# A change to a kernel

A Trainium2 kernel in Tile for eight cores. Each change is traced through the code before it is run; then its result is given, and at the end why.

## The inputs

From the reference program:

~~~python
kernel_name = 'mk_recurrent_d1_jaxref_r8_84aeb4'
~~~

The reference program's inputs, by name, type and shape, before any split over the cores:

~~~text
L0_attn_hidden_states: bfloat16 [4, 512, 512]
L0_attn_W_in: bfloat16 [2048, 512]
L0_attn_conv_w: bfloat16 [1024, 4]
L0_attn_conv_b: bfloat16 [1024]
L0_attn_Wx: bfloat16 [64, 1024]
L0_attn_dt_ln_w: bfloat16 [32]
L0_attn_b_ln_w: bfloat16 [16]
L0_attn_c_ln_w: bfloat16 [16]
L0_attn_Wdt: bfloat16 [1024, 32]
L0_attn_dt_bias: bfloat16 [1024]
L0_attn_A: bfloat16 [1024, 16]
L0_attn_D_param: bfloat16 [1024]
L0_attn_W_out: bfloat16 [512, 1024]
L0_ffn_w_gate: bfloat16 [1376, 512]
L0_ffn_w_up: bfloat16 [1376, 512]
L0_ffn_w_down: bfloat16 [512, 1376]
~~~

## The kernel

This version passes the check below.

~~~python
from concourse import mybir
import concourse.bass as bass
from concourse.libnrt import CoreAddress, get_dma_mask_from_physical
from concourse.replica_groups import logical_to_physical_core_id
AF = mybir.ActivationFunctionType
ALU = mybir.AluOpType
AX = mybir.AxisListType
BF = mybir.dt.bfloat16
F32 = mybir.dt.float32
POOL = mybir.EngineType.Pool
ACT = mybir.EngineType.Activation
G8 = [list(range(8))]
T = 512
H = 512
N = 16
R = 32
DJ = 4
IT = 6
CHUNKS = [(0, 128), (128, 256), (384, 128)]
UGS = [(0, 128), (128, 256), (384, 128)]
EXP_SET = "natural_log_exp_and_others"
SILU_SET = "silu_and_others"
def input_shard_spec():
    return {
        "L0_attn_hidden_states": (("core_a", "core_b"), None, None),
        "L0_attn_conv_w": ("hbm", None),
        "L0_attn_conv_b": ("hbm",),
        "L0_attn_Wx": (None, "hbm"),
        "L0_attn_Wdt": ("hbm", None),
        "L0_attn_dt_bias": ("hbm",),
        "L0_attn_A": ("hbm", None),
        "L0_attn_D_param": ("hbm",),
        "L0_attn_W_out": (None, "hbm"),
        "L0_ffn_w_gate": ("hbm", None),
        "L0_ffn_w_up": ("hbm", None),
        "L0_ffn_w_down": (None, "hbm"),
    }
def _route(arm, r):
    core = arm.logical - arm.logical % 8 + r
    phys = logical_to_physical_core_id(core, arm.node_id_4)
    dst = CoreAddress.from_physical(phys)
    mask = get_dma_mask_from_physical(arm.pa.phys, phys)
    return dict(pid=dst.pnc, routing_id=dst.rid, dma_engine_mask=mask)
def _incs(arm, src, dst):
    base = arm.logical - arm.logical % 8
    a = logical_to_physical_core_id(base + src, arm.node_id_4)
    b = logical_to_physical_core_id(base + dst, arm.node_id_4)
    return bin(get_dma_mask_from_physical(a, b)).count("1")
def kernel(tc, ins, outs):
    nc = tc.nc
    out = outs[0]
    g = {k.replace("L0_attn_", "").replace("L0_ffn_", ""): v for k, v in ins.items()}
    x_d = g["hidden_states"]
    NC_ = len(CHUNKS)
    with (
        tc.sbuf_pool(name="const", bufs=1) as cp,
        tc.sbuf_pool(name="work", bufs=2) as wp,
        tc.sbuf_pool(name="alias", bufs=1) as ap_,
        tc.sbuf_pool(name="hq", bufs=3) as hq,
        tc.psum_pool(name="psb", bufs=1) as psb,
        tc.psum_pool(name="psm", bufs=3) as psm,
        tc.psum_pool(name="psy", bufs=1) as psy,
        tc.tile_pool(name="dram", bufs=1, space=bass.MemoryType.DRAM) as dp,
        tc.manual_schedule(engines={ACT}),
    ):
        def C(shape, dt, name):
            return cp.tile(shape, dt, name=name)
        x_sb = ap_.tile([128, 4, H], BF, name="x_sb", tag="a1")
        xv = x_d[0, :, :].rearrange("(b p) h -> p b h", p=128)
        nc.scalar.dma_start(out=x_sb[:, 0, :], in_=xv[:, 0, :])
        convw_b = C([128, 4, 4], BF, "convw_b")
        nc.scalar.dma_start(out=convw_b[:], in_=g["conv_w"][:, :].rearrange("(j p) n -> p j n", p=128))
        nc.scalar.dma_start(out=x_sb[:, 1, :], in_=xv[:, 1, :])
        nc.scalar.dma_start(out=x_sb[:, 2, :], in_=xv[:, 2, :])
        nc.scalar.preload_act_table_set(EXP_SET)
        nc.scalar.dma_start(out=x_sb[:, 3, :], in_=xv[:, 3, :])
        def vec4(name, w):
            t = C([128, 4, w], BF, name + "_sb")
            nc.sync.dma_start(out=t[:], in_=g[name][:, :].rearrange("(j p) n -> p j n", p=128))
            return t
        pid = nc.sync.partition_id()
        p = nc.sync.snap(pid % 2)
        wuT = ap_.tile([128, 4, 512], BF, name="wuT", tag="a2")
        wgT = C([128, 4, 512], BF, "wgT")
        wxT = C([128, 4, 64], BF, "wxT")
        woT = C([128, 4, 512], BF, "woT")
        fgT = C([128, 4, 688], BF, "fgT")
        fuT = C([128, 4, 688], BF, "fuT")
        fdT = C([128, IT, 512], BF, "fdT")
        Win = g["W_in"]
        nc.sync.dma_start_transpose(out=wuT[:], in_=Win[bass.ds(p * 512, 512), :])
        nc.sync.dma_start_transpose(out=wxT[:], in_=g["Wx"][:, :])
        rows = C([1, 512], BF, "rows")
        nc.sync.dma_start(out=rows[:], in_=g["conv_b"][:].rearrange("(o n) -> o n", o=1))
        wdt_b = vec4("Wdt", R)
        wdtT = C([33, 4, 128], BF, "wdtT")
        nc.sync.dma_start(out=wdtT[32:33, :, :], in_=g["dt_bias"][:].rearrange("(o j n) -> o j n", o=1, j=4))
        lnw = C([128, 64], BF, "lnw")
        for nm, o, w in (("dt_ln_w", 0, 32), ("b_ln_w", 32, 16), ("c_ln_w", 48, 16)):
            nc.sync.dma_start(
                out=lnw[:, o:o + w],
                in_=g[nm][:].rearrange("(o n) -> o n", o=1).to_broadcast([128, w]))
        A_b = vec4("A", N)
        D_b = C([128, 4], BF, "D_b")
        nc.sync.dma_start(out=D_b[:], in_=g["D_param"][:].rearrange("(j p) -> p j", p=128))
        xo = C([128, 4, 256], BF, "xo")
        ident = C([128, 128], BF, "ident")
        nc.gpsimd.memset(ident[:], 0.0)
        nc.gpsimd.affine_select(
            out=ident[:], in_=ident[:], compare_op=ALU.not_equal, fill=1.0, base=0,
            pattern=[[-1, 128]], channel_multiplier=1)
        eps5 = C([128, 1], F32, "eps5")
        nc.gpsimd.memset(eps5[:], 1e-5)
        eps6 = C([128, 1], F32, "eps6")
        nc.gpsimd.memset(eps6[:], 1e-6)
        c40 = C([128, 1], F32, "c40")
        nc.gpsimd.memset(c40[:], 40.0)
        mhalf = C([128, 8], F32, "mhalf")
        nc.gpsimd.memset(mhalf[:], -0.5)
        rinv = C([128, 3], F32, "rinv")
        nc.gpsimd.memset(rinv[:], 1.0 / 16)
        nc.gpsimd.memset(rinv[:, 0:1], 1.0 / 32)
        ones = C([1, 512], BF, "ones")
        nc.gpsimd.memset(ones[:], 1.0)
        uraw = C([128, 4, 3 + T], BF, "uraw")
        nc.gpsimd.memset(uraw[:, :, 0:3], 0.0)
        NA = 6
        LA = 4
        idx16 = C([128, 64, N], BF, "idx16")
        a_bufs = []
        for i in range(NA):
            t = C([128, 1024], F32, f"abuf{i}")
            tl = CHUNKS[0][1]
            nc.gpsimd.memset(t[:].rearrange("p (n t) -> p n t", t=tl)[:, :, 0:1], 0.0)
            a_bufs.append(t)
        zcol = C([128, 8], F32, "zcol")
        last_memset = nc.gpsimd.memset(zcol[:], 0.0)
        gath = C([128, 8, 4, 256], BF, "gath")
        cw_f = C([128, 4, 4], F32, "cw_f")
        dconv = ap_.tile([128, 4, 4, 128], BF, name="dconv", tag="a3")
        dD = C([128, 4, 128], BF, "dD")
        A_f = C([128, 4, N], F32, "A_f")
        D_f = C([128, 4], F32, "D_f")
        xnT = C([128, 4, T], BF, "xnT")
        st = C([128, 4, 6], F32, "st")
        mv = C([128, 4, 2], F32, "mv")
        rs = C([128, 4], F32, "rs")
        xn = x_sb
        u = C([128, 4, T], BF, "u")
        gs = C([128, 4, T], BF, "gs")
        fga = C([128, IT, T], BF, "fga")
        delta = C([128, 4, T], BF, "delta")
        diagA = C([128, 4, 64, N], BF, "diagA")
        diagB = C([128, 4, 64, N], BF, "diagB")
        duT = C([128, 4, 512], BF, "duT")
        Cbc = C([128, N, T], BF, "Cbc")
        ssm_s = C([128, 4, 64], F32, "ssm_s")
        ssm_r = C([128, 4, 64], F32, "ssm_r")
        s_r = C([128, 4, 256], BF, "s_r")
        f_r = C([128, 4, 256], BF, "f_r")
        gsil = C([128, 4, 256], BF, "gsil")
        act = fga
        p0 = C([128, 4, N], BF, "p0")
        a0 = C([128, 4, N], F32, "a0")
        ct_d = dp.tile([N, T], BF, name="ct_d")
        def ln_a(b, act=True):
            nc.vector.bn_stats(st[:, b, :], x_sb[:, b, :])
            nc.vector.bn_aggr(mv[:, b, :], st[:, b, :])
            if not act:
                nc.vector.tensor_scalar(rs[:, b:b + 1], mv[:, b, 1:2], 1e-5, None, ALU.add)
                nc.gpsimd.tensor_tensor(rs[:, b:b + 1], rs[:, b:b + 1], mhalf[:, 0:1], ALU.pow)
                return
            nc.scalar.activation(rs[:, b:b + 1], mv[:, b, 1:2], AF.Ln, bias=eps5[:])
            nc.scalar.activation(rs[:, b:b + 1], rs[:, b:b + 1], AF.Exp, scale=-0.5)
        lst = {}
        def ln_x(b):
            nc.vector.tensor_scalar(
                xn[:, b, :], x_sb[:, b, :], mv[:, b, 0:1], rs[:, b:b + 1],
                ALU.subtract, ALU.mult)
        def ln_t(b):
            pt = psm.tile([128, 4, 128], BF, name="pt", tag="mm")
            for k in range(4):
                nc.tensor.transpose(pt[:, k, :], xn[:, b, k * 128:(k + 1) * 128], ident[:])
            lst[b] = pt
        def ln_e(b, act=False):
            (nc.scalar.copy if act else nc.vector.tensor_copy)(xnT[:, :, b * 128:(b + 1) * 128], lst[b][:])
        pbt = [psb.tile([128, 512], F32, name=f"pbt{i}", tag=f"pbt{i}") for i in range(4)]
        tgl = [0]
        def u_mm(t0, tl, j0):
            w = 4 if tl == 128 else 2
            k = tgl[0] % 4
            tgl[0] += 1
            pu = pbt[k][:].rearrange("p (w t) -> p w t", w=w)
            for jj in range(w):
                j = j0 + jj
                for k in range(4):
                    nc.tensor.matmul(pu[:, jj, 0:tl], wuT[:, k, j * 128:(j + 1) * 128],
                                     xnT[:, k, t0:t0 + tl], start=k == 0, stop=k == 3)
            lst["u", j0] = pu
        def u_ev(t0, tl, j0, act=False):
            w = 4 if tl == 128 else 2
            (nc.scalar.copy if act else nc.vector.tensor_copy)(uraw[:, j0:j0 + w, 3 + t0:3 + t0 + tl], lst["u", j0][:, :, 0:tl])
        def c_mm(t0, tl, j0):
            w = 4 if tl == 128 else 2
            k = tgl[0] % 4
            tgl[0] += 1
            pc = pbt[k][:].rearrange("p (w t) -> p w t", w=w)
            for jj in range(w):
                j = j0 + jj
                for k in range(4):
                    nc.tensor.matmul(pc[:, jj, 0:tl], dconv[:, j, k, :],
                                     uraw[:, j, t0 + k:t0 + k + tl], start=k == 0, stop=False)
                nc.tensor.matmul(pc[:, jj, 0:tl], rows[0:1, j * 128:(j + 1) * 128],
                                 ones[:, 0:tl], start=False, stop=True)
            nc.scalar.activation(u[:, j0:j0 + w, t0:t0 + tl], pc[:, :, 0:tl], AF.Silu)
        def silu_exp(dst, src, w):
            e = wp.tile([128, 512], F32, name="e", tag="zt")[:].rearrange("p (w t) -> p w t", w=w)
            nc.scalar.activation(e, src, AF.Exp, scale=-1.0)
            nc.scalar.activation(e, e, AF.Ln, bias=1.0)
            nc.scalar.activation(e, e, AF.Exp, scale=-1.0)
            return e
        fst = {}
        lazy = {}
        def fsb():
            if "f" not in lazy:
                lazy["f"] = ap_.tile([128, 2, 4, 256], BF, name="f_sb", tag="a2")
            return lazy["f"]
        def ssb():
            if "s" not in lazy:
                lazy["s"] = ap_.tile([128, 2, 4, 256], BF, name="s_sb", tag="a3")
            return lazy["s"]
        def u2_mm(t0, js):
            if js == 0:
                fst[0] = psm.tile([128, 4, 128], F32, name="pu2", tag="mm")
            for j in range(2 * js, 2 * js + 2):
                for k in range(4):
                    nc.tensor.matmul(fst[0][:, j, :], wuT[:, k, j * 128:(j + 1) * 128],
                                     xnT[:, k, t0:t0 + 128], start=k == 0, stop=k == 3)
        def u2_ev(t0):
            nc.scalar.copy(uraw[:, :, 3 + t0:3 + t0 + 128], fst[0][:])
        def conv2_mm(t0, js):
            if js == 0:
                lst["pc2"] = psm.tile([128, 4, 128], F32, name="pc2", tag="mm")
            for j in range(2 * js, 2 * js + 2):
                for k in range(4):
                    nc.tensor.matmul(lst["pc2"][:, j, :], dconv[:, j, k, :],
                                     uraw[:, j, t0 + k:t0 + k + 128], start=k == 0, stop=False)
                nc.tensor.matmul(lst["pc2"][:, j, :], rows[0:1, j * 128:(j + 1) * 128],
                                 ones[:, 0:128], start=False, stop=True)
        def conv2_ev(t0):
            e = wp.tile([128, 512], F32, name="e", tag="zt")[:].rearrange("p (w t) -> p w t", w=4)
            pc = lst["pc2"]
            nc.scalar.activation(e, pc[:], AF.Exp, scale=-1.0)
            nc.scalar.copy(u[:, :, t0:t0 + 128], pc[:])
            nc.scalar.activation(e, e, AF.Ln, bias=1.0)
            sg = wp.tile([128, 4, 128], BF, name="sg", tag="du")
            nc.scalar.activation(sg[:], e, AF.Exp, scale=-1.0)
            lst["e"] = sg
        def conv2_mul(t0):
            nc.vector.tensor_mul(u[:, :, t0:t0 + 128], u[:, :, t0:t0 + 128], lst["e"][:])
        def ssm_pe(t0, tl):
            nb = tl // 128
            pss = psm.tile([128, 4, 64], F32, name="pss", tag="mm")
            for bb in range(nb):
                for j in range(4):
                    nc.tensor.matmul(pss[:, bb, :], u[:, j, t0 + bb * 128:t0 + (bb + 1) * 128],
                                     wxT[:, j, :], start=j == 0, stop=j == 3)
            lst["ssm"] = pss
        def ssm_cp(t0, tl):
            b0, nb = t0 // 128, tl // 128
            nc.vector.tensor_copy(ssm_s[:, b0:b0 + nb, :], lst["ssm"][:, 0:nb, :])
        def ssm_mm(t0, tl):
            ssm_pe(t0, tl)
            ssm_cp(t0, tl)
        def gate_mm(j, h):
            if h == 0:
                fst[0] = psm.tile([128, T], F32, name="pg", tag="mm")
            for k in range(2 * h, 2 * h + 2):
                nc.tensor.matmul(fst[0][:], wgT[:, k, j * 128:(j + 1) * 128], xnT[:, k, :], start=k == 0, stop=k == 3)
        def gate_ev(j):
            nc.scalar.copy(gs[:, j, :], fst[0][:])
        nst = {}
        def norm_1(c):
            t0, tl = CHUNKS[c]
            b0, nb = t0 // 128, tl // 128
            sm = wp.tile([128, nb, 64], F32, name="sm", tag=f"sm{nb}")
            nc.vector.tensor_add(sm[:], ssm_s[:, b0:b0 + nb, :], ssm_r[:, b0:b0 + nb, :])
            sq = wp.tile([128, nb, 64], F32, name="sq", tag=f"sq{nb}")
            nc.vector.tensor_mul(sq[:], sm[:], sm[:])
            ss = wp.tile([128, nb, 3], F32, name="ss", tag=f"ss{nb}")
            nc.vector.reduce_sum(ss[:, :, 0:1], sq[:, :, 0:32], axis=AX.X)
            nc.vector.reduce_sum(ss[:, :, 1:3], sq[:, :, 32:64].rearrange("p b (g n) -> p b g n", g=2), axis=AX.X)
            nc.vector.tensor_mul(ss[:], ss[:], rinv[:].rearrange("p (o g) -> p o g", o=1).to_broadcast([128, nb, 3]))
            sw = wp.tile([128, nb, 64], F32, name="sw", tag=f"sw{nb}")
            nc.vector.tensor_mul(sw[:], sm[:], lnw[:].rearrange("p (o g) -> p o g", o=1).to_broadcast([128, nb, 64]))
            nbt = wp.tile([128, nb, 96], BF, name="nb", tag=f"nb{nb}")
            nc.gpsimd.memset(nbt[:, :, 32:64], 1.0)
            nst[c] = [ss, sw, nbt]
        def norm_2(c):
            ss = nst[c][0]
            if c <= 1:
                nc.gpsimd.tensor_scalar(ss[:], ss[:], 1e-6, None, ALU.add)
                nc.gpsimd.tensor_tensor(ss[:].rearrange("p b g -> p (b g)"), ss[:].rearrange("p b g -> p (b g)"),
                                        mhalf[:, 0:3 * (2 if c == 1 else 1)], ALU.pow)
                return
            nc.scalar.activation(ss[:], ss[:], AF.Ln, bias=eps6[:])
            nc.scalar.activation(ss[:], ss[:], AF.Exp, scale=-0.5)
        def norm_3(c):
            t0, tl = CHUNKS[c]
            nb = tl // 128
            rr, sw, nbt = nst[c]
            nc.vector.tensor_mul(nbt[:, :, 0:32], sw[:, :, 0:32], rr[:, :, 0:1].to_broadcast([128, nb, 32]))
            nc.vector.tensor_mul(nbt[:, :, 64:96].rearrange("p b (g n) -> p b g n", g=2),
                                 sw[:, :, 32:64].rearrange("p b (g n) -> p b g n", g=2),
                                 rr[:, :, 1:3].rearrange("p b (g o) -> p b g o", o=1).to_broadcast([128, nb, 2, 16]))
            ptn = psm.tile([96, nb, 128], BF, name="ptn", tag="mm")
            for bb in range(nb):
                nc.tensor.transpose(ptn[:, bb, :], nbt[:, bb, :], ident[:])
            nst[c] = (nbt, ptn)
        def norm_4(c):
            t0, tl = CHUNKS[c]
            nb = tl // 128
            nbt, ptn = nst[c]
            smT = wp.tile([96, tl], BF, name="smT", tag=f"smT{nb}")
            nc.vector.tensor_copy(smT[:], ptn[:].rearrange("p b t -> p (b t)"))
            nc.sync.dma_start(out=ct_d[:, t0:t0 + tl], in_=smT[80:96, :])
            for h in range(2):
                nc.sync.dma_start(
                    out=Cbc[:, h * 8:h * 8 + 8, t0:t0 + tl],
                    in_=ct_d[h * 8:h * 8 + 8, t0:t0 + tl].rearrange("(o n) t -> o n t", o=1).to_broadcast([128, 8, tl]))
            nst[c] = (nbt, smT)
        def mk_diag(c, bb):
            t0, tl = CHUNKS[c]
            nbt, _ = nst[c]
            (nc.gpsimd if (c, bb) == (1, 0) else nc.vector).tensor_tensor(
                diagB[:, t0 // 128 + bb, :, :], idx16[:],
                nbt[:, bb, 64:80].rearrange("p (o n) -> p o n", o=1).to_broadcast([128, 64, N]),
                ALU.mult)
        zst = {}
        y2 = ap_.tile([128, 4, T], BF, name="y2", tag="a1")
        def nb_z(c, j0):
            t0, tl = CHUNKS[c]
            w = 2 if c == 0 else 512 // tl
            _, smT = nst[c]
            pz = psm.tile([128, w, tl], F32, name="pz", tag="mm")
            for jj in range(w):
                nc.tensor.matmul(pz[:, jj, :], wdtT[:, j0 + jj, :], smT[0:33, :], start=True, stop=True)
            zt = wp.tile([128, 512], F32, name="zt", tag="zt")[:, 0:w * tl].rearrange("p (w t) -> p w t", w=w)
            if c == 0:
                nc.vector.tensor_scalar(zt, pz[:], 40.0, None, ALU.min)
            else:
                nc.scalar.activation(zt, pz[:], AF.Relu, scale=-1.0, bias=c40[:])
                nc.scalar.copy(delta[:, j0:j0 + w, t0:t0 + tl], pz[:])
            zst[c, j0] = (pz, zt)
        def nb_sp(c, j0):
            pz, zt = zst[c, j0]
            if c == 0:
                nc.scalar.activation(zt, zt, AF.Exp)
            else:
                nc.scalar.activation(zt, zt, AF.Exp, scale=-1.0, bias=c40[:])
            if c == 0:
                nc.scalar.activation(zt, zt, AF.Ln, bias=1.0)
            else:
                sp = wp.tile([128, 512], BF, name="sp", tag="du")[:].rearrange("p (w t) -> p w t", w=zt.shape[1])
                nc.scalar.activation(sp, zt, AF.Ln, bias=1.0)
                zst[c, j0] = (pz, sp)
        def nb_du(c, j0):
            t0, tl = CHUNKS[c]
            w = 2 if c == 0 else 512 // tl
            js = slice(j0, j0 + w)
            pz, zt = zst[c, j0]
            dl = delta[:, js, t0:t0 + tl]
            nc.vector.tensor_tensor(dl, zt, pz[:] if c == 0 else dl, ALU.max)
            du = wp.tile([128, 512], BF, name="du", tag="du")[:, 0:w * tl].rearrange("p (w t) -> p w t", w=w)
            nc.vector.tensor_mul(du, delta[:, js, t0:t0 + tl], u[:, js, t0:t0 + tl])
            zst[c, j0] = du
        def nb_T(c, j0):
            t0, tl = CHUNKS[c]
            w, nb = (2 if c == 0 else 512 // tl), tl // 128
            du = zst[c, j0]
            ptd = psm.tile([128, nb, w, 128], BF, name="ptd", tag="mm")
            for b2 in range(nb):
                for jj in range(w):
                    nc.tensor.transpose(ptd[:, b2, jj, :], du[:, jj, b2 * 128:(b2 + 1) * 128], ident[:])
            zst[c, j0] = ptd
        def nb_ev(c, j0):
            t0, tl = CHUNKS[c]
            b0, w, nb = t0 // 128, (2 if c == 0 else 512 // tl), tl // 128
            ptd = zst[c, j0]
            nc.scalar.copy(duT[:, b0:b0 + nb, j0 * 128:(j0 + w) * 128],
                           ptd[:].rearrange("p b j t -> p b (j t)"))
        def a0_mul(c):
            t0, tl = CHUNKS[c]
            nc.vector.tensor_tensor(a0[:], A_f[:], delta[:, :, t0:t0 + 1].to_broadcast([128, 4, N]), ALU.mult)
        def a0_exp(c):
            nc.scalar.activation(a0[:], a0[:], AF.Exp)
        lay = [CHUNKS[0][1]] * NA
        pyt = psy.tile([128, 512], F32, name="pyt")
        order = [(c, j, gr) for c, (t0, tl) in enumerate(CHUNKS) for j in range(4) for gr in range(N * tl // 1024)]
        ngrp = len(order)
        first = {c: order.index((c, 0, 0)) for c in range(NC_)}
        first[NC_] = ngrp
        pbs, hs, qs = {}, {}, {}
        def gparams(gi):
            c, j, gr = order[gi]
            t0, tl = CHUNKS[c]
            G = 1024 // tl
            return c, j, gr, t0, tl, G, gr * G
        def g_exps(gi):
            c, j, gr, t0, tl, G, n0 = gparams(gi)
            k = gi % NA
            at = a_bufs[k][:].rearrange("p (n t) -> p n t", t=tl)
            if lay[k] < tl:
                lay[k] = tl
            if lay[k] != tl:
                lay[k] = tl
                nc.scalar.activation(at[:, :, 0:1], zcol[:, 0:G].rearrange("p (g o) -> p g o", o=1), AF.Copy)
            if c == 0 and gi != 4:
                for hf in range(2):
                    pe = psm.tile([128, G // 2, tl], F32, name="pe", tag="mm")
                    for i in range(G // 2):
                        for rr in (0, 64):
                            nc.tensor.matmul(pe[rr:rr + 64, i, :], diagA[rr:rr + 64, j, :, n0 + hf * G // 2 + i],
                                             delta[rr:rr + 64, j, t0:t0 + tl], start=True, stop=True)
                    nc.scalar.activation(at[:, hf * G // 2:(hf + 1) * G // 2, 1:tl], pe[:, :, 1:tl], AF.Exp)
                return
            for i in range(G):
                nc.scalar.activation(at[:, i, 1:tl], delta[:, j, t0 + 1:t0 + tl], AF.Exp,
                                     scale=A_f[:, j, n0 + i:n0 + i + 1])
        r0s, scs = {}, {}
        SYNC = mybir.DependencyInfo(mybir.DependencyClass.Sync, mybir.DependencyReason.DATA)
        def b_half(sg, r):
            c, j, gr, t0, tl, G, n0 = gparams(sg // 2)
            b0, nb, per = t0 // 128, tl // 128, G // 2
            ns = n0 + (sg % 2) * per
            pv = pbt[sg % 4][:].rearrange("p (n b r t) -> p n b r t", n=per, b=nb, r=2)
            for bb in range(nb):
                mm = nc.tensor.matmul(
                    pv[:, :, bb, r, :],
                    duT[64 * r:64 * r + 64, b0 + bb, j * 128:(j + 1) * 128],
                    diagB[64 * r:64 * r + 64, b0 + bb, :, ns:ns + per].rearrange("p t n -> p n t"),
                    start=True, stop=True)
                if r == 1 and bb == 0:
                    tc.add_manual_dep(mm.ins, scs[sg - 2].ins.name, SYNC, reason="bank order")
                yield
            if r == 0:
                r0s[sg] = mm
            elif c > 0:
                pv = pbt[sg % 4][:].rearrange("p (n t) -> p n t", n=per)
                nc.tensor.matmul(pv[:, :, 0], ident[:], p0[:, j, ns:ns + per],
                                 start=False, stop=True, skip_group_check=True)
        def b_step(sg):
            gens = []
            if sg + 3 < 2 * ngrp:
                gens.append(b_half(sg + 3, 0))
            if sg + 1 < 2 * ngrp:
                gens.append(b_half(sg + 1, 1))
            while gens:
                gens = [x for x in gens if next(x, 0) is None]
        def b_prologue():
            def go(sg, r):
                for _ in b_half(sg, r):
                    pass
            def tick(k):
                t = nc.vector.tensor_copy(mv[:, k, 0:1], mv[:, 3, 0:1])
                tc.add_manual_dep(t.ins, r0s[k].ins.name, SYNC, reason="bank order")
                scs[k - 2] = t
            go(0, 0)
            tick(0)
            go(1, 0)
            tick(1)
            go(0, 1)
            go(2, 0)
        def g_scan(gi, half):
            c, j, gr, t0, tl, G, n0 = gparams(gi)
            sg, hg = 2 * gi + half, G // 2
            if half == 0:
                hs[gi] = hq.tile([128, G, tl], BF, name="h", tag="h")
            sc = nc.vector.tensor_tensor_scan(
                hs[gi][:, half * hg:half * hg + hg, :].rearrange("p n t -> p (n t)"),
                a_bufs[gi % NA][:, half * 512:half * 512 + 512],
                pbt[sg % 4][:], 0.0, ALU.mult, ALU.add)
            scs[sg] = sc
            if sg + 2 in r0s:
                tc.add_manual_dep(sc.ins, r0s[sg + 2].ins.name, SYNC, reason="bank order")
        def g_carry(gi):
            c, j, gr, t0, tl, G, n0 = gparams(gi)
            if c + 1 < NC_:
                nc.gpsimd.tensor_copy(p0[:, j, n0:n0 + G], hs[gi][:, :, tl - 1])
        def g_q(gi, eng):
            c, j, gr, t0, tl, G, n0 = gparams(gi)
            q = hq.tile([128, G, tl], BF, name="q", tag="q")
            h = hs.pop(gi)
            qs[gi] = q
            return eng.tensor_tensor(q[:], h[:], Cbc[:, n0:n0 + G, t0:t0 + tl], ALU.mult)
        def py_of(gi):
            c, j, gr, t0, tl, G, n0 = gparams(gi)
            return pyt[:, (j % 2) * 256:(j % 2) * 256 + tl]
        def g_sum(gi):
            c, j, gr, t0, tl, G, n0 = gparams(gi)
            py = py_of(gi)
            if gr == 0:
                nc.tensor.matmul(py, dD[:, j, :], u[:, j, t0:t0 + tl], start=True, stop=False)
            q = qs.pop(gi)
            for i in range(G):
                nc.tensor.matmul(py, ident[:], q[:, i, :], start=False, stop=n0 + i == N - 1)
        def g_y(gi):
            c, j, gr, t0, tl, G, n0 = gparams(gi)
            if n0 + G == N:
                ys = y2[:, j, t0:t0 + tl]
                if (c, j) > (1, 0):
                    nc.vector.tensor_mul(ys, py_of(gi), gs[:, j, t0:t0 + tl])
                else:
                    nc.vector.tensor_copy(ys, py_of(gi))
        def carry(c, j):
            nc.gpsimd.tensor_tensor(p0[:, j, :], p0[:, j, :], a0[:, j, :], ALU.mult)
        def gating(c):
            t0, tl = CHUNKS[c]
            js = slice(0, 4 if c == 0 else 1)
            nc.vector.tensor_mul(y2[:, js, t0:t0 + tl], y2[:, js, t0:t0 + tl], gs[:, js, t0:t0 + tl])
        ost = {}
        def op_mm(b, j0, j1):
            if j0 == 0:
                ost[b] = psm.tile([128, 512], F32, name="po", tag="mm")
            for j in range(j0, j1):
                nc.tensor.matmul(ost[b][:], y2[:, j, b * 128:(b + 1) * 128], woT[:, j, :],
                                 start=j == 0, stop=j == 3)
        def op_ev(b):
            nc.scalar.copy(ssb()[:, :, b, :], ost.pop(b)[:].rearrange("p (f h) -> p f h", f=2))
        def ffn_gate(it, h, w=None):
            i0 = it * 128 if it < 5 else 560
            if h == 0:
                fst[0] = psm.tile([128, T], F32, name="fg", tag="mm")
            for k in range(2 * h, 2 * h + 2):
                nc.tensor.matmul(fst[0][:], (w or fgT)[:, k, i0:i0 + 128], xnT[:, k, :], start=k == 0, stop=k == 3)
        def ffn_gate_ev(it):
            nc.scalar.copy(fga[:, it, :], fst[0][:])
        kept = []
        def keep(it):
            kept.append((it, fst[0]))
        def silus():
            nc.scalar.preload_act_table_set(SILU_SET)
            for it, t in kept:
                nc.scalar.activation(fga[:, it, :], t[:], AF.Silu)
            nc.scalar.activation(gs[:], gs[:], AF.Silu)
            for hh in range(2):
                s = slice(hh * 2, hh * 2 + 2)
                nc.scalar.activation(fga[:, s, :], fga[:, s, :], AF.Silu)
            nc.scalar.preload_act_table_set(EXP_SET)
        def ffn_up(it, h):
            ffn_gate(it, h, fuT)
        def ffn_up_ev(it):
            t = wp.tile([128, T], BF, name="up", tag="du")
            nc.scalar.copy(t[:], fst[0][:])
            lst["up", it] = t
        def ffn_up_dve(it):
            nc.vector.tensor_mul(act[:, it, :], fst[0][:], fga[:, it, :])
        def ffn_up_mul(it):
            nc.vector.tensor_mul(act[:, it, :], lst.pop(("up", it))[:], fga[:, it, :])
        def ffn_down(b, h):
            if h == 0:
                fst[0] = psm.tile([128, 512], F32, name="pd", tag="mm")
            for it in range(3 * h, 3 * h + 3):
                nc.tensor.matmul(fst[0][:], act[:, it, b * 128:(b + 1) * 128], fdT[:, it, :],
                                 start=it == 0, stop=it == IT - 1)
        def ffn_down_ev(b):
            nc.scalar.copy(fsb()[:, :, b, :], fst[0][:].rearrange("p (f h) -> p f h", f=2))
        def send_peer(cc, dst, src, sem):
            for arm in tc.SwitchCoreId([POOL], n=128):
                me = arm.logical % 8
                cc.remote_dma(dst, src, remote_sem=cc.sems[sem], **_route(arm, me ^ 1))
            cc.wait_inc(cc.sems[sem], 16, acquire=[dst], expected_ns=1500)
        def late_weights():
            nc.sync.dma_start_transpose(out=wgT[:], in_=Win[bass.ds(p * 512 + 1024, 512), :])
            nc.sync.dma_start_transpose(out=fgT[:], in_=g["w_gate"][:, :])
            nc.sync.dma_start_transpose(out=fuT[:], in_=g["w_up"][:, :])
            for half in range(2):
                o0 = p * 256 if half == 0 else 256 - p * 256
                nc.sync.dma_start_transpose(
                    out=fdT[:, 0:5, half * 256:(half + 1) * 256],
                    in_=g["w_down"][bass.ds(o0, 256), 0:640])
                nc.sync.dma_start_transpose(
                    out=fdT[:, 5:6, half * 256:(half + 1) * 256],
                    in_=g["w_down"][bass.ds(o0, 256), 560:688])
                nc.sync.dma_start_transpose(
                    out=woT[:, :, half * 256:(half + 1) * 256],
                    in_=g["W_out"][bass.ds(o0, 256), :])
            nc.sync.dma_start(
                out=xo[:], in_=x_d[0, :, bass.ds(p * 256, 256)].rearrange("(b p) h -> p b h", p=128))
        def pin(ins, behind):
            tc.add_manual_dep(ins, behind.ins.name, mybir.DependencyInfo(
                mybir.DependencyClass.NoSync, mybir.DependencyReason.DATA), reason="order")
        def dconv_v(j):
            for k in range(4):
                nc.vector.tensor_scalar(dconv[:, j, k, :], ident[:], cw_f[:, j, k:k + 1], None, ALU.mult)
        b1, b2 = UGS[0][1] // 128, UGS[-1][0] // 128
        early = tc.manual_schedule(engines={POOL, mybir.EngineType.PE, mybir.EngineType.DVE})
        early.__enter__()
        warm = psm.tile([128, 512], F32, name="warm", tag="mm")
        def warmup(n):
            for i in range(n):
                nc.tensor.matmul(warm[:, 0:128], ident[:], ident[:], start=True, stop=True)
        def dconv_a(j):
            for k in range(4):
                nc.scalar.mul(dconv[:, j, k, :], ident[:], cw_f[:, j, k:k + 1])
        def gset():
            nc.gpsimd.memset(gath[:].rearrange("p a b c -> p (a b c)").bitcast(F32), 0.0)
        for r in range(2):
            rs_ = slice(64 * r, 64 * r + 64)
            nc.gpsimd.tensor_copy(idx16[rs_], ident[rs_, rs_].rearrange("p (t o) -> p t o", o=1).to_broadcast([64, 64, N]))
        warmup(32)
        ln_a(0)
        nc.vector.tensor_copy(cw_f[:], convw_b[:])
        ln_x(0)
        ln_t(0)
        dconv_a(3)
        dconv_a(2)
        nc.scalar.preload_act_table_set(SILU_SET)
        dconv_v(0)
        ln_e(0)
        dconv_v(1)
        ln_a(1, False)
        warmup(14)
        u_mm(*UGS[0], 0)
        u_ev(*UGS[0], 0)
        ln_a(2, False)
        ln_x(1)
        ln_a(3, False)
        warmup(18)
        with tc.collective(replica_groups=G8, alternate_barrier_sems=True, shared_outs=[ssm_r[:]], sems=2) as cc:
            pin(cc.barrier_signals[0], last_memset)
            c_mm(*UGS[0], 0)
            ln_t(1)
            ln_x(2)
            ln_e(1)
            ln_t(2)
            ln_e(2)
            ssm_mm(*UGS[0])
            ptw = psm.tile([128, 4, 128], BF, name="ptw", tag="mm")
            for j in range(4):
                nc.tensor.transpose(ptw[0:32, j, :], wdt_b[:, j, :], ident[:])
            send_peer(cc, ssm_r[:, 0:b1, :], ssm_s[:, 0:b1, :], 0)
            for j in range(4):
                nc.vector.tensor_tensor(
                    diagA[:, j, :, :], idx16[:], A_b[:, j:j + 1, :].to_broadcast([128, 64, N]), ALU.mult)
            ln_x(3)
            gset()
            u_mm(*UGS[1], 0)
            u_ev(*UGS[1], 0, True)
            u_mm(*UGS[1], 2)
            u_ev(*UGS[1], 2, True)
            ln_t(3)
            nc.scalar.copy(wdtT[0:32, :, :], ptw[0:32, :, :])
            nc.vector.tensor_copy(A_f[:], A_b[:])
            ln_e(3)
            nc.vector.tensor_copy(D_f[:], D_b[:])
            for j in range(4):
                nc.scalar.mul(dD[:, j, :], ident[:], D_f[:, j:j + 1])
            c_mm(*UGS[1], 0)
            c_mm(*UGS[1], 2)
            nc.scalar.preload_act_table_set(EXP_SET)
            for f in (norm_1, norm_2, norm_3, norm_4):
                f(0)
            nb_z(0, 0)
            nb_z(0, 2)
            mk_diag(0, 0)
            ssm_mm(*UGS[1])
            u2_mm(384, 0)
            u2_mm(384, 1)
            send_peer(cc, ssm_r[:, b1:b2, :], ssm_s[:, b1:b2, :], 1)
        late_weights()
        for j0 in (0, 2):
            nb_sp(0, j0)
        u2_ev(384)
        nb_du(0, 0)
        nb_T(0, 0)
        nb_ev(0, 0)
        nb_du(0, 2)
        early.__exit__(None, None, None)
        fills = {}
        def F(h, f, *a):
            fills.setdefault(h, []).append((f, a))
        def run(h):
            for f, a in fills.pop(h, []):
                f(*a)
        nxt = [2]
        def LOOK(i):
            return 2 if i < 6 else (3 if i < 9 else 4)
        def warm_fill(n=2):
            w = psm.tile([128, 512], F32, name="warm3", tag="mm")
            for k in range(n):
                nc.tensor.matmul(w[:], ident[:], xnT[:, 0, :], start=True, stop=True)
        def keep_warm():
            w = psm.tile([128, 512], F32, name="warm2", tag="mm")
            for k in range(2):
                nc.tensor.matmul(w[:], ident[:], xnT[:, 0, :], start=True, stop=True)
        def slot(i):
            if i:
                b_step(2 * i)
            if i >= 2:
                g_sum(i - 2)
            while nxt[0] < min(ngrp, i + LOOK(i) + 1):
                g_exps(nxt[0])
                nxt[0] += 1
            g_scan(i, 0)
            run(2 * i)
            if i == ngrp - 1:
                g_y(i - 2)
                keep_warm()
            b_step(2 * i + 1)
            g_scan(i, 1)
            if 2 <= i < ngrp - 1:
                g_y(i - 2)
            r = None
            if i >= 1:
                g_carry(i - 1)
                r = g_q(i - 1, nc.gpsimd)
            run(2 * i + 1)
            return r
        t2 = UGS[-1][0]
        def norms(c, h):
            F(h, norm_1, c)
            F(h + 1, norm_2, c)
            F(h + 2, norm_3, c)
            F(h + 3, norm_4, c)
        def nbs(c, j0, h, g):
            F(h, nb_z, c, j0)
            F(h, nb_sp, c, j0)
            F(h + g, nb_du, c, j0)
            F(h + g + 1, nb_T, c, j0)
            F(h + g + 1, nb_ev, c, j0)
        for h in range(4):
            F(h, warm_fill, 1)
        F(0, norm_3, 1)
        nbs(1, 0, 4, 3)
        nbs(1, 2, 8, 4)
        F(0, mk_diag, 1, 0)
        F(1, mk_diag, 1, 1)
        F(1, norm_4, 1)
        F(11, a0_mul, 1)
        F(11, a0_exp, 1)
        F(5, conv2_mm, t2, 0)
        F(6, conv2_mm, t2, 1)
        F(6, conv2_ev, t2)
        F(9, conv2_mul, t2)
        F(12, ssm_pe, *UGS[-1])
        F(13, ssm_cp, *UGS[-1])
        items = [(gate_mm, gate_ev, j) for j in range(4)] + [(ffn_gate, ffn_gate_ev, it) for it in range(IT)]
        for k, (m, e, x) in enumerate(items):
            F(7 + 2 * k, m, x, 0)
            F(8 + 2 * k, m, x, 1)
            if k < 8:
                F(8 + 2 * k, e, x)
            else:
                F(8 + 2 * k, keep, x)
        for h in range(28, 34):
            F(h, warm_fill)
        S2 = 27
        F(24, lambda: nc.gpsimd.memset(fdT[0:80, 5, :], 0.0))
        F(S2, silus)
        U0 = 34
        for it in range(IT):
            F(U0 + 2 * it, ffn_up, it, 0)
            F(U0 + 2 * it + 1, ffn_up, it, 1)
            if it < 4:
                F(U0 + 2 * it + 1, ffn_up_dve, it)
            else:
                F(U0 + 2 * it + 1, ffn_up_ev, it)
                F(U0 + 2 * it + 2, ffn_up_mul, it)
        D0 = U0 + 2 * IT
        for b in range(4):
            F(D0 + 2 * b, ffn_down, b, 0)
            F(D0 + 2 * b + 1, ffn_down, b, 1)
            F(D0 + 2 * b + 1, ffn_down_ev, b)
        F(2 * first[1] - 3, carry, 1, 0)
        man = tc.manual_schedule(engines={POOL, mybir.EngineType.PE, mybir.EngineType.DVE})
        with man:
            g_exps(0)
            norm_1(1)
            norm_2(1)
            b_prologue()
            b_step(0)
            nb_T(0, 2)
            nb_ev(0, 2)
            g_exps(1)
            for gi in range(8):
                slot(gi)
            with tc.collective(replica_groups=G8, alternate_barrier_sems=True, shared_outs=[s_r[:], f_r[:], gath[:], ssm_r[:, 3:4, :]], sems=2 + 2 * NC_) as cc:
                def f_exchange():
                    send_peer(cc, f_r[:], fsb()[:, 1, :, :], 0)
                def f_sum():
                    nc.vector.tensor_add(gsil[:], fsb()[:, 0, :, :], f_r[:])
                def f_silu():
                    nc.scalar.preload_act_table_set(SILU_SET)
                    nc.scalar.activation(gsil[:], gsil[:], AF.Silu)
                def s_send(c):
                    t0, tl = CHUNKS[c]
                    bs = slice(t0 // 128, (t0 + tl) // 128)
                    send_peer(cc, s_r[:, bs, :], ssb()[:, 1, bs, :], 2 + c)
                def comb_a(po):
                    t1 = wp.tile([128, 1, 256], F32, name="t1a", tag="zt")
                    nc.vector.tensor_mul(t1[:, 0, :], po, gsil[:, 3, :])
                    nc.vector.tensor_add(t1[:], t1[:], xo[:, 3:4, :])
                    lst["t1"] = t1
                def comb_b(c):
                    t0, tl = CHUNKS[c]
                    bs = slice(t0 // 128, (t0 + tl) // 128)
                    t2_ = wp.tile([128, tl // 128, 256], BF, name="t2", tag=f"t1{tl // 128}")
                    nc.vector.tensor_mul(t2_[:], s_r[:, bs, :], gsil[:, bs, :])
                    nc.vector.tensor_add(gath[:, 0, bs, :], t2_[:], lst["t1"][:])
                def comb(c, k):
                    t0, tl = CHUNKS[c]
                    bs = slice(t0 // 128, (t0 + tl) // 128)
                    nbk = tl // 128
                    if k == 0:
                        lst["cb", c] = wp.tile([128, nbk, 256], BF, name="t1", tag=f"t1{nbk}")
                        nc.vector.tensor_add(lst["cb", c][:], ssb()[:, 0, bs, :], s_r[:, bs, :])
                    t1 = lst["cb", c]
                    if k == 1:
                        nc.vector.tensor_mul(t1[:], t1[:], gsil[:, bs, :])
                    if k == 2:
                        nc.vector.tensor_add(gath[:, 0, bs, :], t1[:], xo[:, bs, :])
                def gsend(c):
                    t0, tl = CHUNKS[c]
                    bs = slice(t0 // 128, (t0 + tl) // 128)
                    for arm in tc.SwitchCoreId([POOL], n=128):
                        me = arm.logical % 8
                        if me != 0:
                            cc.remote_dma(gath[:, me, bs, :],
                                          gath[:, 0, bs, :], remote_sem=cc.sems[2 + NC_ + c], **_route(arm, 0))
                        else:
                            n = sum(_incs(arm, r, 0) for r in range(1, 8))
                            cc.wait_inc(cc.sems[2 + NC_ + c], n, acquire=[gath[:, 1:8, bs, :]], expected_ns=3000)
                    ov = out[:, t0:t0 + tl, :].rearrange("b (k p) (f h) -> p b f k h", p=128, f=2)
                    if tl == 128:
                        for h in range(4):
                            (nc.scalar if c == NC_ - 1 and h % 2 else nc.sync).dma_start(
                                out=out[h, t0:t0 + 128, :].rearrange("p (f h) -> p f h", f=2),
                                in_=gath[:, 2 * h:2 * h + 2, t0 // 128, :])
                    else:
                        for r in range(8):
                            nc.sync.dma_start(out=ov[:, r // 2, r % 2, :, :], in_=gath[:, r, bs, :])
                def ssm_last():
                    send_peer(cc, ssm_r[:, 3:4, :], ssm_s[:, 3:4, :], 1)
                F(17, ssm_last)
                F(20, norm_1, 2)
                F(20, norm_2, 2)
                F(23, norm_3, 2)
                F(24, norm_4, 2)
                nbs(2, 0, 24, 6)
                F(30, mk_diag, 2, 0)
                for c in range(1, NC_):
                    gpj = N * CHUNKS[c][1] // 1024
                    for j in range(4):
                        if first[c] + j * gpj - 2 >= 8:
                            F(2 * (first[c] + j * gpj) - 3, carry, c, j)
                F(38, a0_mul, 2)
                F(39, a0_exp, 2)
                F(36, gating, 0)
                F(38, op_mm, 0, 0, 2)
                F(39, op_mm, 0, 2, 4)
                F(39, op_ev, 0)
                F(42, s_send, 0)
                F(D0 + 9, f_exchange)
                F(D0 + 12, f_sum)
                F(D0 + 12, f_silu)
                for b, h in ((1, 54), (2, 56)):
                    F(h, op_mm, b, 0, 2)
                    F(h + 1, op_mm, b, 2, 4)
                    F(h + 1, op_ev, b)
                F(42, gating, 1)
                F(59, s_send, 1)
                for h in range(57, 63):
                    F(h, warm_fill)
                F(56, comb, 0, 0)
                F(60, comb, 0, 1)
                F(61, comb, 0, 2)
                F(61, comb, 1, 0)
                F(62, comb, 1, 1)
                F(62, comb, 1, 2)
                F(62, gsend, 0)
                for gi in range(8, ngrp):
                    slot(gi)
                q = hq.tile([128, 8, 128], BF, name="q", tag="q")
                h = hs.pop(ngrp - 1)
                qs[ngrp - 1] = q
                gsend(1)
                nc.vector.tensor_tensor(q[:], h[:], Cbc[:, 8:16, CHUNKS[-1][0]:T], ALU.mult)
                g_sum(ngrp - 2)
                op_mm(3, 0, 2)
                g_sum(ngrp - 1)
                op_mm(3, 2, 3)
                g_y(ngrp - 1)
                op_mm(3, 3, 4)
                po = ost.pop(3)
                nc.scalar.copy(ssb()[:, 1, 3, :], po[:, 256:512])
                comb_a(po[:, 0:256])
                s_send(2)
                comb_b(2)
                gsend(2)
~~~

## The check

Each version is built for the chip and then run in the instruction-level simulator with its race detector on. The run must end, and the outputs must be finite and agree with the reference within bounds. A version can fail by a data race, a semaphore race, a deadlock, NaN or inf, wrong values, a read of memory that it has not written, or a refusal by the build. The simulator fills memory that was never written with NaN and refuses most reads of bytes that still belong to an earlier tile. Tile gives a tile its slot at its first write; tiles of one tag take their slots in the order in which the code first writes them, while other ready work may be reordered; a deadlock over slots is found when the kernel is built. The race detector takes semaphore waits and drains, with what follows from them, as order. Queue order serves between TensorE's matmuls and transposes, except in the row-tile case below; on another engine it does not order a compute instruction's write after an earlier compute instruction's read, whatever the distance. It also counts as data races, when nothing orders them, two engines on one PSUM bank and 32-partition quadrant, reads included; two matmuls from different row tiles of one tiling mode into one bank and quadrant; and two Pool instructions in which different Q7 cores both read or both write the same 16 partitions, the cores being counted from each operand's start partition. A wait on an engine's compute instruction covers its earlier compute instructions. Most reads of SBUF or PSUM bytes last written under another tensor's name are refused, padding included.

## Change 1, to the kernel above

~~~diff
--- before.py
+++ after.py
@@ -337,6 +337,7 @@
                 nbt[:, bb, 64:80].rearrange("p (o n) -> p o n", o=1).to_broadcast([128, 64, N]),
                 ALU.mult)
         zst = {}
+        SPV = {(1, 2)}
         y2 = ap_.tile([128, 4, T], BF, name="y2", tag="a1")
         def nb_z(c, j0):
             t0, tl = CHUNKS[c]
@@ -346,7 +347,7 @@
             for jj in range(w):
                 nc.tensor.matmul(pz[:, jj, :], wdtT[:, j0 + jj, :], smT[0:33, :], start=True, stop=True)
             zt = wp.tile([128, 512], F32, name="zt", tag="zt")[:, 0:w * tl].rearrange("p (w t) -> p w t", w=w)
-            if c == 0:
+            if c == 0 or (c, j0) in SPV:
                 nc.vector.tensor_scalar(zt, pz[:], 40.0, None, ALU.min)
             else:
                 nc.scalar.activation(zt, pz[:], AF.Relu, scale=-1.0, bias=c40[:])
@@ -354,7 +355,7 @@
             zst[c, j0] = (pz, zt)
         def nb_sp(c, j0):
             pz, zt = zst[c, j0]
-            if c == 0:
+            if c == 0 or (c, j0) in SPV:
                 nc.scalar.activation(zt, zt, AF.Exp)
             else:
                 nc.scalar.activation(zt, zt, AF.Exp, scale=-1.0, bias=c40[:])
@@ -370,7 +371,7 @@
             js = slice(j0, j0 + w)
             pz, zt = zst[c, j0]
             dl = delta[:, js, t0:t0 + tl]
-            nc.vector.tensor_tensor(dl, zt, pz[:] if c == 0 else dl, ALU.max)
+            nc.vector.tensor_tensor(dl, zt, pz[:] if c == 0 or (c, j0) in SPV else dl, ALU.max)
             du = wp.tile([128, 512], BF, name="du", tag="du")[:, 0:w * tl].rearrange("p (w t) -> p w t", w=w)
             nc.vector.tensor_mul(du, delta[:, js, t0:t0 + tl], u[:, js, t0:t0 + tl])
             zst[c, j0] = du
@@ -737,8 +738,8 @@
         F(0, mk_diag, 1, 0)
         F(1, mk_diag, 1, 1)
         F(1, norm_4, 1)
-        F(11, a0_mul, 1)
-        F(11, a0_exp, 1)
+        F(12, a0_mul, 1)
+        F(12, a0_exp, 1)
         F(5, conv2_mm, t2, 0)
         F(6, conv2_mm, t2, 1)
         F(6, conv2_ev, t2)
~~~

### Trace

1. The hunks, in order.
 - `SPV = {(1, 2)}`: a plain Python set.
 - `nb_z`: for (1,2) `zt` (tag "zt") now comes from a DVE `min` of `pz` (PSUM tag "mm"). The ACT Relu and the ACT copy into `delta[:, 2:4, 128:384]` vanish.
 - `nb_sp`: the Exp loses its scale and bias.
 - `nb_du`: max of `zt` with `pz` instead of `delta`, so `pz` lives longer.
 - `a0_mul`, `a0_exp` for chunk 1 move from half 11 to half 12. No semaphore is named.

2. Shapes and legality. For c=1, `w = 512 // 256 = 2`, so `pz` is [128,2,256] fp32, 2048 bytes, one bank. The `min` has one PSUM input and an fp32 SBUF output. In `nb_sp` the second `if c == 0` is unchanged, so (1,2) writes bf16 `sp` and stores `(pz, sp)`. `nb_du` then reads `sp` from SBUF and `pz` from PSUM: one PSUM tensor input, which the Trainium skill's PSUM page allows on VectorE.

3. Does anything read `delta[:, 2:4, 128:384]` before its new first write? That write is `nb_du(1,2)` at half 8+4=12. `a0_mul(1)` reads column 128 of all four j; at half 11 it would meet unwritten bytes. It is now at 12, and `nbs(1, 2, 8, 4)` registers before `F(12, a0_mul, 1)`, so it follows in DVE program order, with a tracked RAW. `g_exps(8)` and `g_exps(9)` come in slot 6 (limit 6+3+1=10) ahead of `run(12)`, but use j=0, finished by `nb_du(1,0)` at 7. Groups 16 and up, j=2, start at slot 12. No early reader exists.

4. Is `a0` ready for its users? `first[1]` = 8, so `carry(1,0)` runs at half 13, after `a0_exp` at 12. Later carries for chunk 1 fall at 21, 29 and 37; `a0_mul(2)` overwrites at 38. The order holds.

5. Can holding `pz` from 8 to 12 exhaust three "mm" slots?
 - Half 8: `g_exps(6)` uses two `pe` tiles beside `pg` from half 7; each goes after its ACT Exp. Then `ptd`(1,0), `pz`, and `pg`'s second half: three live.
 - Half 9: `pz` and a new `pg`; `ptd` and the old `pg` go by ACT copies.
 - Half 10: `g_exps(7)` needs two `pe` tiles with one slot left. The first is filled, ACT reads it, the second reuses it. Those Exps precede `gate_ev(1)` on ACT and wait only for `a_bufs[1]`, scanned in slot 1.
 - Half 11: `pz` and `pg`. Half 12: these plus `pss`, three.
 - Half 13: `pz` is released by `nb_du`; `pss`, `ptd`, `pg` fit.

6. Would strict rotation of slots make half 10 a cycle? The second `pe` would land on `pz`'s slot and PE would wait for DVE at half 12, behind scans needing PE. However, the passing code already takes `pg`, `pe`, `pe`, `ptd` in halves 7 and 8, with `pg`'s second matmuls behind `ptd` on PE. Rotation would hang that version, so any free slot serves.

7. Do the queues wait in a circle? The `min` stands behind `g_scan(4, 0)` on DVE and waits for `nb_z` on PE. PE work before it needs `scs[7]` and q from slot 3, both earlier. ACT Exp waits for the `min`; `nb_du` at 12 waits for that earlier Ln; `a0_exp` waits for `a0_mul`, whose DVE predecessors need only ACT work already queued. Each edge points backwards.

8. SBUF tags. For "zt", the tiles before are `zt`(1,0) and conv2's `e`, both finished by half 6 on ACT. For "du", `sp`(1,2) takes the place of `du`(1,0) after `nb_T(1,0)`, while `sg` lives to 9; `du`(1,2) at 12 finds `sg`'s slot. That sequence is unaltered.

9. PSUM bank use: after the matmuls only DVE touches `pz`; ACT no longer does. The bank's next TensorE write waits for the release after the max. Two live tiles never share a bank, so no collision appears.

10. Values: ln(1+exp(min(z,40))) equals the former expression, and max with fp32 z loses nothing. exp(40) is finite. `a0` for j=2,3 formerly read raw z at 11; it now reads softplus, which is closer to the intended decay.

11. Weighing: the riskiest new access is the late read of `pz` at half 12 under three slots, closed by the single-slot progress of `g_exps(7)`; the unwritten-delta danger is closed by `F(12, a0_mul, 1)`. A pass is forecast.

Verdict before the run: it passes the check (chance of passing: 89 in 100).

### Result

The version passed the check.

## Why change 1 passed

A near version read memory that it had not written, or went out of bounds:

~~~text
concourse.bass_interp.WorkerFailure: Worker process crashed during simulation: 1 (exit code 1), 2 (exit code 1), 3 (exit code 1), 4 (exit code 1), 5 (exit code 1), 6 (exit code 1), 7 (exit code 1), 8 (exit code 1)
Worker 1 raised RuntimeError: Attempt to read data for sbuf tensor delta_201 (id: 51) accessed memory that's partially uninitialized
(The other workers' errors are in this exception's `raised`, and on stderr.)
~~~

From that version to this one:

~~~diff
--- before.py
+++ after.py
@@ -739,6 +739,6 @@
         F(1, mk_diag, 1, 1)
         F(1, norm_4, 1)
-        F(11, a0_mul, 1)
-        F(11, a0_exp, 1)
+        F(12, a0_mul, 1)
+        F(12, a0_exp, 1)
         F(5, conv2_mm, t2, 0)
         F(6, conv2_mm, t2, 1)
~~~

The change moves the first write of `delta[:, 2:4, 128:384]`. Before it, `nc.scalar.copy(delta[:, j0:j0 + w, t0:t0 + tl], pz[:])` in `nb_z(1, 2)` filled those bytes at half 8. For (1, 2) that copy is now skipped, so the first writer is the `ALU.max` in `nb_du`, which `nbs(1, 2, 8, 4)` places at half 12.

The reader most exposed is `a0_mul(1)`, which takes `delta[:, :, t0:t0 + 1]`, column 128 of all four j. `F(12, a0_mul, 1)` puts it in the same half, and because the `nbs` line is registered earlier, `run(12)` issues `nb_du` first; both are DVE instructions and the read depends on the write.

The near version differs only in `F(11, a0_mul, 1)` and `F(11, a0_exp, 1)`. There the read is traced before any write of column 128 of j=2 and 3, and the simulator's message names the tensor: `delta_201` "partially uninitialized", since that column of j=0 and 1 had been written at halves 4 and 7. The rule comes from the check and that message. The message does not name the instruction, but the only lines that differ move `a0_mul(1)` and its Exp, and of these two only `a0_mul(1)` reads `delta`.

The result still arrives in time: `carry(1, 0)` runs at half 13.

On a chip. No chip run of this version is shown, and a pass in the simulator leaves that open.

The trace in hindsight. The forecast was right, and step 3 decided it: the write at half 8+4=12, the read moved to 12, and the registration order. Step 4 closes the other side, with `carry` at 13.

Step 5 says "`pz` is released by `nb_du`" at half 13; `nb_du(1, 2)` runs at half 12, so the release belongs there. It also says the `g_exps(7)` Exps "wait only for `a_bufs[1]`, scanned in slot 1"; they also wait for the matmuls that fill `pe`.

Step 7 says that the DVE predecessors of `a0_mul` "need only ACT work already queued"; `g_scan(6, 0)` also needs the matmuls of `b_step` on PE, which are queued earlier too, so the conclusion stands.

Step 6 infers the allocator's behaviour from the passing code; the pass agrees with it in that no slot deadlock arises. Step 10's remark on the former raw z at half 11 holds: the softplus maximum came at 12.

To carry over. When a change removes the early fill of part of a tile, find the new first write and check every reader of the whole tile against it, including reads of a single column across all slices, by half-slot and by registration order within the half.
